# A change to a kernel

A Trainium2 kernel in raw Bass. Each change is traced through the code before it is run; then its result is given, and at the end why.

## The inputs

From the reference program:

~~~python
kernel_name = 'mk_gps_d2_gnn_r16_280b8b'
~~~

The reference program's inputs, by name, type and shape:

~~~text
x: float32 [3125, 256]
src: int32 [50000]
dst: int32 [50000]
edge_type_8: int32 [50000]
L0_gnn_W: float32 [8, 256, 256]
L0_gnn_attn_src: float32 [8, 32]
L0_gnn_attn_dst: float32 [8, 32]
L0_mix_W_qkv: float32 [256, 384]
L0_mix_W_out: float32 [128, 256]
L0_mix_b_out: float32 [256]
L0_ffn_Wr: float32 [256, 8]
L0_ffn_W1s: float32 [256, 1024]
L0_ffn_b1s: float32 [1024]
L0_ffn_W2s: float32 [1024, 256]
L0_ffn_b2s: float32 [256]
L0_ffn_W1p: float32 [8, 256, 1024]
L0_ffn_b1p: float32 [8, 1024]
L0_ffn_W2p: float32 [8, 1024, 256]
L0_ffn_b2p: float32 [8, 256]
L1_gnn_W1: float32 [256, 256]
L1_gnn_b1: float32 [256]
L1_gnn_W2: float32 [256, 256]
L1_gnn_att_src: float32 [256]
L1_gnn_att_dst: float32 [256]
L1_gnn_b2: float32 [256]
L1_mix_w_qkv: float32 [256, 768]
L1_mix_b_qkv: float32 [768]
L1_mix_norm_g: float32 [256]
L1_mix_norm_b: float32 [256]
L1_mix_w_fc1: float32 [256, 768]
L1_mix_b_fc1: float32 [768]
L1_mix_w_fc2: float32 [768, 256]
L1_mix_b_fc2: float32 [256]
L1_ffn_attention_mask: float32 [8, 1, 1, 256]
L1_ffn_wr: float32 [256, 1]
L1_ffn_br: float32 [1]
L1_ffn_w1: float32 [256, 1024]
L1_ffn_b1: float32 [1024]
L1_ffn_w2: float32 [1024, 256]
L1_ffn_b2: float32 [256]
~~~

## The kernel

This version passes the check below. Parts that the changes do not touch are left out, as marked.

~~~python
import itertools
from contextlib import ExitStack, contextmanager
import concourse.bass as bass
from concourse import mybir
ALU = mybir.AluOpType
ACT = mybir.ActivationFunctionType
AX = mybir.AxisListType
F32 = mybir.dt.float32
I32 = mybir.dt.int32
BF16 = mybir.dt.bfloat16
P = 128
N = 3125
D = 256
DC = D // P
NT = (N + P - 1) // P
NP = NT * P
# ... lines 17 to 21 left out
CH = 16
# ... lines 23 to 25 left out
def before(u, slots, unroll=U):
# ... lines 27 to 30 left out
def earlier(i, u, slots, unroll=U):
# ... lines 32 to 45 left out
def stage(nc, *names):
    here = next(STAGES)
    sems = [nc.alloc_semaphore(f"{n}_{here}") for n in names]
# ... lines 49 to 66 left out
    def sb(self, name, shape, dt=F32):
        return self.ctx.enter_context(self.nc.sbuf_tensor(name, shape, dt))
# ... lines 69 to 73 left out
        self.mean2, self.mean, self.gap, self.gap2, self.m2, self.var, self.sd, self.r0, self.r1, self.r2, self.r3, self.rs = (
            m.sb(tag + n, [P, NT]) for n in ("mean2", "mean", "gap", "gap2", "m2", "var", "sd", "r0", "r1", "r2", "r3", "rs"))
    def variance(self, dve, link, lo, many, made):
        of = slice(lo, lo + many)
        st = self.st[:, of, :]
        mean2, mean, gap, gap2, m2, var = (v[:, of] for v in (self.mean2, self.mean, self.gap, self.gap2, self.m2, self.var))
# ... lines 80 to 87 left out
        of = slice(lo, lo + many)
        var, r0, r1, r2, r3, rs = (v[:, of] for v in (self.var, self.r0, self.r1, self.r2, self.r3, self.rs))
# ... lines 90 to 98 left out
        def _(pool):
            pool.iota(c.iota[:], [[1, P]], 0, 0, allow_small_or_imprecise_dtypes=True)
            pool.iota(part[:], [[0, 1]], 0, 1, allow_small_or_imprecise_dtypes=True)
            pool.iota(c.head[:], [[P, DC], [-D0, H0]], 0, 1, allow_small_or_imprecise_dtypes=True)
            pool.iota(c.token[:], [[P, NT]], 0, 1, allow_small_or_imprecise_dtypes=True).then_inc(iotas, 1)
        @block.sync
        def _(sp):
            full = (NT - 1) * P
            sp.dma_start(x[:, 0:NT - 1, :], x_in[0:full].rearrange("(t p) d -> p t d", p=P)).then_inc(x_loaded, 16)
            sp.wait_ge(x_zeroed, 1)
            sp.dma_start(x[0:TAIL, NT - 1, :], x_in[full:N]).then_inc(x_loaded, 16)
            sp.wait_ge(x_loaded, 32)
# ... lines 111 to 128 left out
        self.iota = m.sb("iota", [P, P])
# ... lines 130 to 132 left out
        self.token = m.sb("token", [P, NT])
# ... lines 134 to 138 left out
def layer_norm(nc, tag, c, x, xnt, xn=None, gain=None, bias=None):
# ... lines 140 to 143 left out
        mean2, mean, gap, gap2, m2, var, vareps, sd, r0, r1, r2, r3, rs = (
            m.sb(tag + n, [P, NT]) for n in ("mean2", "mean", "gap", "gap2", "m2", "var", "vareps", "sd", "r0", "r1", "r2", "r3", "rs"))
# ... lines 146 to 228 left out
        def _(sp):
            sp.dma_start(w[:], a["L0_gnn_W"].rearrange("r o f -> (r o) f").rearrange("(q p) f -> p q f", p=P)).then_inc(w_loaded, 16)
            for s, n in enumerate(("attn_src", "attn_dst")):
                sp.dma_start(av[:, s, :], a["L0_gnn_" + n].rearrange("h d -> (h d)").rearrange("(k p) -> p k", p=P),
                             allow_slow_non_contiguous=True).then_inc(av_loaded, 16)
            sp.dma_start(cat[:, :, CK:CS], a["L0_mix_W_qkv"].rearrange("(k p) j -> p k j", p=P)[:, :, P:3 * P]).then_inc(kv_loaded, 16)
            sp.wait_ge(kv_loaded, 16)
        @block.vector
        def _(dve):
            dve.wait_ge(av_loaded, 32)
            for k in range(DC):
                for s in range(2):
                    dve.tensor_scalar(heads[:, k, s, :], c.head32[:, k, :], av[:, s, k:k + 1], None,
                                      ALU.mult).then_inc(blocked, 1)
# ... lines 243 to 276 left out
HALF = G // 2
# ... lines 278 to 281 left out
CHUNKS = [(lo, min(CH, G - lo)) for lo in range(0, G, CH)]
# ... lines 283 to 286 left out
        self.step = m.sb("e_step", [BH, 2, BLK])
        self.back = m.sb("e_back", [BH, 2, BLK])
        self.first = m.sb("e_first", [BH, 2, BLK])
        self.last = m.sb("e_last", [BH, 2, BLK])
# ... lines 291 to 299 left out
        self.same = m.sb("e_same", [1, G])
# ... lines 301 to 319 left out
        def _(dve):
            dve.memset(raw[:, 1, 1, :], FAR)
            dve.memset(raw[:, 0, 1, :], 0)
            dve.memset(raw[:, 2, 1, :], 0).then_inc(zeroed, 1)
# ... lines 324 to 329 left out
        def _(sp):
            sp.wait_ge(packed_up, 1)
            for h in range(2):
                sp.dma_start(packed[h * BH:(h + 1) * BH], pk[:, h, :]).then_inc(stored, 16)
            sp.wait_ge(stored, 32)
# ... lines 335 to 352 left out
        def _(pe):
            pe.matmul(total[:, 0:NT + 1], c.ones[0:BH, :], cnt[:], start=True, stop=True).then_inc(totalled, 1)
            for q, src in enumerate((rawf[:, 0], vrow)):
                for h in range(2):
                    for k in range(K2):
                        last = pe.transpose(turn[:, q, (h * K2 + k) * P:(h * K2 + k) * P + BH],
                                            src[:, h, k * P:(k + 1) * P], c.ident[0:BH, 0:BH])
                last.then_inc(block_turned, 1)
        @block.scalar
        def _(act):
            for q, dst in enumerate((e.block_src, e.block_row)):
                act.wait_ge(block_turned, q + 1)
                act.copy(dst[:].rearrange("p k (h b) -> p k h b", h=2),
                         turn[:, q, :].rearrange("p (h k b) -> p k h b", h=2, k=K2)[:, :, :, 0:BH]).then_inc(block_kept, 1)
# ... lines 367 to 400 left out
        row = m.sb("g_row", [P, 2], I32)
        below = m.sb("g_below", [P, 2, NB])
        got = m.sb("g_got", [HALF, 2, BLK], I32)
# ... lines 404 to 411 left out
        same = m.sb("g_same", [H0, NB])
        prev = m.sb("g_prev", [H0, NB])
        this = m.sb("g_this", [H0, NB])
        step = m.sb("g_step", [HALF, 2, BLK + 1])
# ... lines 416 to 422 left out
        def _(sp):
            sp.wait_ge(low_made, 1)
            for h in range(2):
                sp.dma_start(low_row[h * BH:(h + 1) * BH], low[:, h, :]).then_inc(rows_out, 16)
            sp.wait_ge(local_cast, 1)
            for h in range(2):
                sp.dma_start(local_row[h * HALF:(h + 1) * HALF], cast[:, h, :]).then_inc(rows_out, 16)
            sp.wait_ge(rows_out, 64)
# ... lines 431 to 588 left out
PARTS = 3
def several(nc, engine, row, lo, many, top, waited=False):
# ... lines 591 to 602 left out
VW = H0 * HW
# ... lines 604 to 616 left out
        landed, stored = (landed0, landed1, landed2), (stored0, stored1, stored2)
# ... lines 618 to 621 left out
        of = m.sb("p_of", [P, 2, K2, U, H0 * R0])
# ... lines 623 to 633 left out
        mo = m.sb("p_mo", [P, D])
        ring = m.ps("p_ring", [P, 4, 512])
# ... lines 636 to 646 left out
        def _(pool):
            pool.wait_ge(preset, 1)
            for v in range(UNITS):
                if v >= 2:
                    pool.wait_ge(picked, v - 1)
                pool.tensor_tensor(of[:, v % 2], rid[:].rearrange("p h r -> p (h r)").unsqueeze(1).unsqueeze(1).broadcast_to([P, K2, U, H0 * R0]),
                                   e.rel[:, :, v * U:(v + 1) * U].unsqueeze(3).broadcast_to([P, K2, U, H0 * R0]), ALU.subtract).then_inc(masked, 1)
        @block.sync
        def _(sp):
            sp.dma_start(wq[:], a["L0_mix_W_qkv"].rearrange("(k p) j -> p k j", p=P)[:, :, 0:P]).then_inc(loaded, 16)
            sp.dma_start(wo[:], a["L0_mix_W_out"]).then_inc(loaded, 16)
            units = local_row.rearrange("(b g) e -> b (g e)", g=U)
            for v in range(UNITS):
                if v >= NV:
                    sp.wait_ge(hot, v - NV + 1)
                sp.dma_start(brow[:, v % NV, :], units[v:v + 1].broadcast_to([P, BT * P])).then_inc(landed[v % NV], 16)
# ... lines 663 to 795 left out
        self.block, self.multiplied, self.kept = names
        self.xnt, self.w, self.mask, self.ring = xnt, w, mask, ring
        self.keys, self.vals, self.sc_src, self.sc = keys, vals, sc_src, sc
    def tiles(self, lo, hi):
        multiplied, kept, ring = self.multiplied, self.kept, self.ring
        @self.block.tensor
        def _(pe):
            for t in range(lo, hi):
                if t >= 2:
                    pe.wait_ge(kept, t - 1)
                for k in range(DC):
                    last = pe.matmul(ring[:, t % 2, 0:WIDE], self.xnt[:, k, t * P:(t + 1) * P], self.w[:, k, :], start=(k == 0), stop=(k == DC - 1))
                last.then_inc(multiplied, 1)
        @self.block.scalar
        def _(act):
            for t in range(lo, hi):
                act.wait_ge(multiplied, t + 1)
                act.activation(self.keys[:, t, :], ring[:, t % 2, 0:P], ACT.Identity, bias=self.mask[:, t:t + 1])
                act.copy(self.vals[:, t, :], ring[:, t % 2, P:2 * P])
                act.copy(self.sc_src[:, t, :], ring[:, t % 2, 2 * P:2 * P + R0 * H0])
                act.copy(self.sc[:, t, :], ring[:, t % 2, 2 * P + R0 * H0:WIDE]).then_inc(kept, 1)
# ... lines 817 to 832 left out
    step = 2
    steps = [(h, q) for h in range(2) for q in range(0, channels, step)]
    first = [(h, q, min(step, heads - q)) for h in range(2) for q in range(0, heads, step)]
    per = len(first) // 2
# ... lines 837 to 881 left out
        def _(act):
            for h in range(2):
                act.wait_ge(shifted, h + 1)
                act.activation(s[:, h], s[:, h], ACT.Exp, scale=-1.0).then_inc(exped, 1)
            for n, (h, q) in enumerate(steps):
                act.wait_ge(back_turned, n + 1)
                src = turn[:, n % 2, :].rearrange("p (j k g) -> p k g j", j=step, k=K2)
                act.copy(out[:, :, h * BH:(h + 1) * BH, q:q + step], src[:, :, 0:BH, :]).then_inc(back_kept, 1)
# ... lines 890 to 965 left out
        def _(pool):
            for b in range(NB):
                if b >= slots:
                    pool.wait_ge(freed, b - slots + 1)
                for k in range(K2):
                    pool.indirect_dma_start(rows[:, b % slots, k, :], None, table,
                                            bass.IndirectOffsetOnAxis(index[:, k, b:b + 1], 0)).then_inc(gathered[b % slots], 16)
        @block.sync
        def _(sp):
            for b in range(NB):
                sp.wait_ge(gathered[b % slots], 16 * K2 * (b // slots + 1))
                sp.sem_inc(ready, 1)
                if LAG <= b < NB - slots + LAG:
                    pairs = sp.value_load(e.upto[0:1, b - LAG:b - LAG + 1], min_val=1, max_val=G)
                    sp.wait_ge(weighted, pairs)
                    sp.sem_inc(freed, 1)
# ... lines 982 to 1055 left out
        self.xnt, self.x, self.act_func, self.weights = xnt, x, act_func, weights
        self.fb = weights[2].shape[1]
        steps = []
        for lo in range(0, NT, 2):
# ... lines 1060 to 1062 left out
        for i, step in enumerate(steps):
            self.due[6 + i * (G - 12) // len(steps)].append(step)
    def place(self, m, sems, up_ps):
        self.up, self.shaped, self.down, self.biased, self.added = sems
# ... lines 1067 to 1069 left out
        w1, b1, w2, b2 = self.weights
        for lo, many, f, t in self.due[n]:
# ... lines 1072 to 1090 left out
        w1, b1, w2, b2 = self.weights
        for lo, many, f, t in self.due[n]:
# ... lines 1093 to 1100 left out
        w1, b1, w2, b2 = self.weights
        for lo, many, f, t in self.due[n - 2] if n >= 2 else ():
# ... lines 1103 to 1110 left out
RING, FREE = 28, CH + LEAD
def attend(nc, c, e, xnt, x_in, dst, one, g, bo, table, acc):
# ... lines 1113 to 1115 left out
    first = {lo: pc for pc, (lo, m) in enumerate(CHUNKS)}
    step_of = {lo - LEAD + i: (pc, lo, m, i) for pc, (lo, m) in enumerate(CHUNKS) for i in range(LEAD + 1)}
    with Mem(nc) as m_, stage(nc, "cleared", "ready", "freed", "apart", "hot", "weighted", "multiplied", "summed",
# ... lines 1119 to 1155 left out
        def _(pool):
            for b in range(NB):
                if b >= RING:
                    pool.wait_ge(freed, b - RING + 1)
                for k in range(K2):
                    pool.indirect_dma_start(rows[:, b % RING, k, :], None, table,
                                            bass.IndirectOffsetOnAxis(e.block_row[:, k, b:b + 1], 0)).then_inc(gathered[b % RING], 16)
        @block.sync
        def _(sp):
            for b in range(NB):
                sp.wait_ge(gathered[b % RING], 16 * K2 * (b // RING + 1))
                sp.sem_inc(ready, 1)
                if FREE <= b < NB - RING + FREE:
                    pairs = sp.value_load(e.upto[0:1, b - FREE:b - FREE + 1], min_val=1, max_val=G)
                    sp.wait_ge(weighted, pairs)
                    sp.sem_inc(freed, 1)
# ... lines 1172 to 1300 left out
        def _(dve):
# ... lines 1302 to 1371 left out
            def weigh(n, b):
# ... lines 1373 to 1377 left out
                row = rows[:, bass.ds(b % RING, 1), :, 0:VW].squeeze(1)
# ... lines 1379 to 1397 left out
            blks, tiles = [], []
            for n in range(-LEAD, G + 2):
# ... lines 1400 to 1419 left out
                if n >= 2:
                    if (n - 2) % U == 0:
                        tiles = several(nc, mybir.EngineType.DVE, e.tile, n - 2, U, NT)
# ... lines 1423 to 1426 left out
        def _(pool):
            for t in tensors:
                pool.memset(t, 0.0)
NX = 8
TOP_BIG = 1.0e6
GM = 256
NS = NX
NBIG = 2 * N // GM
NG = NBIG + NS
NSLOT = NBIG * GM + NS * P
HALVES = NSLOT // P
assert (2 * N + NX * (P - 1)) // P <= HALVES and GM == 2 * P and NBIG == 3 * NS and NSLOT % (8 * P) == 0
def route_and_share(nc, c, acc, degree, xnt, x, xn, router, weights, loads, best, slots, expert, rows):
    w1, b1, w2, b2 = weights
# ... lines 1441 to 1447 left out
    half = chunk // 2
    with Mem(nc) as m, stage(nc, "router_loaded", "loaded", "divided", "joined", "stats", "varied", "preset", "rooted", "normed", "turned", "kept",
# ... lines 1450 to 1456 left out
        mo = Moments(m, "r_")
# ... lines 1458 to 1464 left out
        same = m.sb("r_same", [P, NT, NX])
        place = m.sb("r_place", [P, NT, NX])
        first = m.sb("r_first", [P, NT])
# ... lines 1468 to 1480 left out
        row = m.sb("pl_row", [P, 2, NT])
        spare = m.sb("pl_spare", [P, 2, NT])
# ... lines 1483 to 1492 left out
        def _(sp):
            sp.dma_start(wr[:], router, allow_slow_non_contiguous=True).then_inc(router_loaded, 16)
            for dst, of in loads:
                sp.dma_start(dst, of, allow_slow_non_contiguous=True).then_inc(loaded, 16)
# ... lines 1497 to 1546 left out
        def _(act):
# ... lines 1548 to 1561 left out
            for j in range(NT // U):
                for f in range(fb):
                    v = j * fb + f
                    act.wait_ge(up, v + 1)
                    if j and f == 0:
                        act.wait_ge(down, j * U)
                    act.activation(hid[:, f, :].rearrange("p (n t) -> p n t", n=2), up_ps[:, f % 2, :, 0:half],
                                   ACT.Gelu, bias=b1[:, f:f + 1]).then_inc(shaped, 1)
# ... lines 1570 to 1573 left out
        def _(pool):
            pool.memset(minus_half[:], -0.5).then_inc(preset, 1)
            pool.wait_ge(preset, 1)
            for g in range(NT // U):
# ... lines 1578 to 1584 stand in the diff
            done = [0]
            def link(ins):
                done[0] += 1
# ... lines 1588 to 1591 left out
            def add(t):
                dve.tensor_tensor(x[:, t, :], x[:, t, :], b2[:], ALU.add).then_inc(biased, 1)
                dve.wait_ge(biased, t + 1)
                dve.wait_ge(down, t + 1)
                dve.tensor_tensor(x[:, t, :], x[:, t, :], down_ps[:, t % 2, 0:D], ALU.add).then_inc(added, 1)
            def prepare(g):
                of = slice(g * U, (g + 1) * U)
                v = heads[:, of, :, 0:D0]
                dve.tensor_tensor(v, v, den[:, of, :].unsqueeze(3).broadcast_to([P, U, H0, D0]), ALU.mult).then_inc(divided, 1)
# ... lines 1601 to 1607 left out
                for t in range(g * U, (g + 1) * U):
                    dve.bn_stats(mo.st[:, t, :], x[:, t, :]).then_inc(stats, 1)
                dve.wait_ge(stats, (g + 1) * U)
                mo.variance(dve, link, g * U, U, varied)
# ... lines 1612 to 1618 stand in the diff
            link(dve.tensor_scalar(den[:], heads[:, :, :, D0], 1e-12, None, ALU.add))
            link(dve.reciprocal(den[:], den[:]))
            for g in range(3):
# ... lines 1622 to 1638 left out
            dve.tensor_tensor(logits[:], logits[:], wide(top[:]), ALU.subtract).then_inc(lowered, 1)
# ... lines 1640 to 1688 left out
                link(dve.tensor_tensor(mine[:, n], one[:, n], pos[:].rearrange("p e t -> p t e"), ALU.mult))
            link(dve.tensor_reduce(row[:], mine[:], AX.X, ALU.add))
            for n in range(2):
# ... lines 1692 to 1697 stand in the diff
                dve.memset(index[:, NBIG + j:NBIG + j + 2], float(NBIG + j // 2))
            link(dve.tensor_scalar(back[:], c.iota[:, 0:NX], -1.0, float(NS - 1), ALU.mult, ALU.add))
            link(dve.tensor_tensor(less[:], cum_pairs[:].unsqueeze(1).broadcast_to([P, NG, NX]),
# ... lines 1701 to 1705 left out
            dve.tensor_scalar(beyond[:], gid[:, NBIG:NG], float(NX), None, ALU.is_ge)
            link(dve.tensor_tensor(odd_gid[:], odd_gid[:], gid[:, NBIG:NG], ALU.subtract))
            link(dve.tensor_tensor(odd_gid[:], odd_gid[:], beyond[:], ALU.mult))
            link(dve.tensor_tensor(gid[:, NBIG:NG], gid[:, NBIG:NG], odd_gid[:], ALU.add))
            dve.tensor_scalar(expert[:], gid[:], float(NX - 1), None, ALU.min)
            for t in range(PLACED + 1, NT):
# ... lines 1712 to 1726 stand in the diff
            pool.indirect_dma_start(rows, bass.IndirectOffsetOnAxis(slots[:, n, t:t + 1], 0), xn[:, t, :], None).then_inc(scattered, 16)
    pool.wait_ge(scattered, 16 * 2 * NT)
# ... lines 1729 to 1748 stand in the diff
        turn = m.ps("x_turn", [P, DC, GM])
        up_ps = m.ps("x_up", [P, 3, 512])
        down_ps = m.ps("x_down", [P, 2, 512])
        @block.sync
        def _(sp):
            def load_first(i, v):
                b, at, lo, many = v % 2, *where(i, v)
                e = sp.value_load(expert[0:1, bass.ds(at, 1)], min_val=0, max_val=NX - 1)
# ... lines 1757 to 1789 stand in the diff
                b, many = v % 2, gt[v]
                pe.wait_ge(have_rows[b], (i * 2 + v // 2 + 1) * 16)
                pe.wait_ge(kept, i * 4 + v + 1)
                for k in range(DC):
                    for j in range(many):
                        last = pe.transpose(turn[:, k, j * P:(j + 1) * P], xr[:, b, j, k * P:(k + 1) * P], c.ident[:])
                last.then_inc(turned, 1)
            def body(i, more):
                for v in range(4):
# ... lines 1799 to 1801 left out
                    for f in range(fb):
                        pe.wait_ge(shaped, g * fb + f + 1 - before(f, 3, fb) + CREDIT)
# ... lines 1804 to 1806 left out
                        last.then_inc(up, 1)
# ... lines 1808 to 1811 left out
                    pe.wait_ge(shaped, (g + 1) * fb + CREDIT)
                    pe.wait_ge(second[b], (i * 2 + v // 2 + 1) * 32)
                    for j in range(gt[v]):
                        pe.wait_ge(out_made[1 - b], i * 2 + v // 2 + 1)
                        for f in range(fb):
                            last = pe.matmul(down_ps[:, j, 0:D], hid[:, f, j * P:(j + 1) * P], w2[:, b, f, :], start=(f == 0), stop=(f == fb - 1))
                        last.then_inc(down, 1)
# ... lines 1819 to 1823 left out
        def _(act):
# ... lines 1825 to 1828 left out
            def body(i, more):
                for v in range(4):
                    b, width = v % 2, gt[v] * P
                    for f in range(fb):
                        act.wait_ge(up, (i * 4 + v) * fb + f + 1)
                        act.activation(hid[:, f, 0:width], up_ps[:, f % 3, 0:width], ACT.Gelu, bias=b1[:, b, f:f + 1]).then_inc(shaped, 1)
# ... lines 1835 to 1838 left out
            act.sem_inc(kept, 1)
            act.sem_inc(shaped, CREDIT)
            keep_rows(0, 0)
            with act.Fori(0, NS - 1) as i:
                body(i, True)
            body(NS - 1, False)
# ... lines 1845 to 1859 stand in the diff
            block, loaded, cleared, chain, rooted, added, stats, varied, deviated, normed, turned, kept, multiplied, scaled, stored, *got):
        y = m.sb("je_y", [P, depth, 2, D])
        mo = Moments(m, "je_")
# ... lines 1863 to 1879 stand in the diff
            sp.wait_ge(stored, 16 * (NT // U))
        @block.vector
        def _(dve):
# ... lines 1883 to 1887 left out
            def normalise(lo):
# ... lines 1889 to 1893 left out
                for t in range(lo, lo + U):
                    dve.tensor_scalar(xn[:, t, :], x[:, t, :], mo.mean[:, t:t + 1], mo.rs[:, t:t + 1],
                                      ALU.subtract, ALU.mult).then_inc(normed, 1)
            dve.memset(h1[:, NT, :], 0.0).then_inc(cleared, 1)
            link(dve.tensor_scalar(deg[:], degree[:], 1.0, None, ALU.add))
            dve.wait_ge(rooted, 1)
            link(dve.reciprocal(r0[:], root[:]))
            link(dve.tensor_tensor(r1[:], r0[:], r0[:], ALU.mult))
            link(dve.tensor_tensor(r2[:], r1[:], deg[:], ALU.mult))
# ... lines 1903 to 1909 stand in the diff
                    dve.scalar_tensor_tensor(out=x[:, t, :], in0=y[:, t % depth, n, :], scalar=best[:, n, t:t + 1],
                                             in1=x[:, t, :], op0=ALU.mult, op1=ALU.add).then_inc(added, 1)
                dve.wait_ge(added, 2 * t + 2)
                dve.bn_stats(mo.st[:, t, :], x[:, t, :]).then_inc(stats, 1)
# ... lines 1914 to 1936 left out
        def _(act):
            def scale(t):
                act.wait_ge(multiplied, t + 1)
                act.activation(h1[:, t, :], prod[:, t % 3, 0:D], ACT.Identity, scale=dinv[:, t:t + 1]).then_inc(scaled, 1)
# ... lines 1941 to 1955 left out
    t1 = m.sb(tag + "w1", [P, DC, hidden])
# ... lines 1957 to 1966 left out
def mlp(nc, tag, c, xnt, x, act_func, weights, ride=None):
    w1, b1, w2, b2 = weights
    fb = w2.shape[1]
    chunk = U * P
    half = chunk // 2
# ... lines 1972 to 1976 left out
        up_ps = m.ps(tag + "up", [P, 2, 2, 512])
        down_ps = m.ps(tag + "down", [P, 2, 512])
# ... lines 1979 to 1996 left out
        def _(act):
            act.sem_inc(shaped, CREDIT)
            with act.Fori(0, NT // U) as j:
                for f in range(fb):
                    act.wait_ge(up, j * fb + f + 1)
                    act.activation(hid[:, f, :].rearrange("p (n t) -> p n t", n=2), up_ps[:, f % 2, :, 0:half],
                                   act_func, bias=b1[:, f:f + 1]).then_inc(shaped, 1)
# ... lines 2004 to 2021 left out
        def _(sp):
            for dst, src in pairs:
                sp.dma_start(dst, src, allow_slow_non_contiguous=True).then_inc(loaded, 16)
            sp.wait_ge(loaded, 16 * len(pairs))
# ... lines 2026 to 2030 left out
def score2(nc, c, e, att_target, own, local_row, low_row, s, source, banks, room):
# ... lines 2032 to 2037 left out
    with Mem(nc) as m, stage(nc, "hot", "low_hot", "matched", "low_matched", "scored", "masked", "picked", "low_scored", "high_made",
# ... lines 2039 to 2041 left out
        row, low = loads[0:3], loads[3:6]
# ... lines 2043 to 2067 left out
        def _(pe):
            for v in range(units):
# ... lines 2070 to 2078 left out
                if v < UNITS:
                    at = several(nc, mybir.EngineType.PE, e.tile, v * U, U, NT)
# ... lines 2081 to 2103 left out
        def _(act):
            for q in range(2):
                act.wait_ge(red_turned, q + 1)
                act.copy(red[:, q], turn[0:HALF, q, :].rearrange("p (h e) -> p h e", h=2)).then_inc(red_kept, 1)
            for q in range(2):
                act.wait_ge(chosen, q + 1)
                act.copy(s[:, :, q, :], pick[0:BH, q, :].rearrange("p (h e) -> p h e", h=2)).then_inc(s_kept, 1)
# ... lines 2111 to 2150 left out
        def _(sp):
            sp.dma_start(w2e[:, :, 0:D], w2.rearrange("(k p) d -> p k d", p=P)).then_inc(loaded, 16)
            for s, v in enumerate((att_src, att_dst)):
                sp.dma_start(att[:, s, :], row_of(v).broadcast_to([P, D])).then_inc(loaded, 16)
        @block.vector
        def _(dve):
            dve.wait_ge(loaded, 48)
            for s in range(2):
                dve.tensor_tensor(tmp[s][:], w2e[:, :, 0:D], att[:, s, :].unsqueeze(1).broadcast_to([P, DC, D]), ALU.mult).then_inc(multiplied, 1)
            for s in range(2):
                dve.wait_ge(multiplied, s + 1)
                dve.tensor_reduce(w2e[:, :, D + s], tmp[s][:], AX.X, ALU.add)
# ... lines 2163 to 2217 left out
        def _(act):
            for t in range(NT):
                act.wait_ge(turned, t + 1)
                if t >= 3:
                    act.wait_ge(multiplied, t - 2)
                act.activation(ht[:, t % 3, :], turn[:, t % 2, 0:D], ACT.Relu).then_inc(relued, 1)
        @block.sync
        def _(sp):
            for lo in range(0, NT, U):
                sp.wait_ge(kept, lo + U)
                sp.dma_start(table[lo * P:(lo + U) * P].rearrange("(t p) d -> p t d", p=P), out[:, lo:lo + U, 0:D]).then_inc(stored, 16)
            sp.wait_ge(stored, 16 * (NT // U))
H1, D1 = 4, 64
def convolve_and_mix(nc, c, e, xnt, wqkv, bkv, bq, table, acc, x, gain, shift, wqt, g):
# ... lines 2232 to 2242 left out
    with Mem(nc) as m, stage(nc, "ready", "freed", "apart", "hot", "multiplied", "summed", "kv_made", "kv_kept", "in_context",
# ... lines 2244 to 2252 left out
        mean2, mean, gap, gap2, m2, var, vareps, sd, r0, r1, r2, r3, rs = (
            m.sb("cm_" + n, [P, NT]) for n in ("mean2", "mean", "gap", "gap2", "m2", "var", "vareps", "sd", "r0", "r1", "r2", "r3", "rs"))
# ... lines 2255 to 2268 left out
        ring = m.ps("cm_ring", [P, 2, 512])
# ... lines 2270 to 2273 left out
        def _(pool):
            for b in range(NB):
                if b >= SLOTS:
                    pool.wait_ge(freed, b - SLOTS + 1)
                for k in range(K2):
                    pool.indirect_dma_start(rows[:, b % SLOTS, k, :], None, table,
                                            bass.IndirectOffsetOnAxis(e.block_src[:, k, b:b + 1], 0)).then_inc(gathered[b % SLOTS], 16)
        @block.sync
        def _(sp):
            for b in range(NB):
                sp.wait_ge(gathered[b % SLOTS], 16 * K2 * (b // SLOTS + 1))
                sp.sem_inc(ready, 1)
                if LAG <= b < NB - SLOTS + LAG:
                    pairs = sp.value_load(e.upto[0:1, b - LAG:b - LAG + 1], min_val=1, max_val=G)
                    sp.wait_ge(multiplied, pairs)
                    sp.sem_inc(freed, 1)
# ... lines 2290 to 2393 left out
        def _(dve):
# ... lines 2395 to 2400 left out
            for n in range(G):
# ... lines 2402 to 2466 left out
                if n % U == 0:
                    tiles = several(nc, mybir.EngineType.DVE, e.tile, n, U, NT)
# ... lines 2469 to 2474 left out
def finish(nc, c, acc, table, degree, bias, x, xnt, router, mlp_in, w, cnt, gate):
    fb = 8
    half = U * P // 2
# ... lines 2478 to 2488 left out
    with Mem(nc) as m, stage(nc, "fetched0", "fetched1", "router_loaded", "mlp_loaded", "copied", "chain", "joined", "divided",
# ... lines 2490 to 2498 left out
        mo = Moments(m, "fi_")
# ... lines 2500 to 2502 left out
        w1 = m.sb("fi_w1", [P, DC, fb * P])
# ... lines 2504 to 2516 left out
        def _(sp):
            def fetch(g):
                sp.dma_start(h[:, g % 2], table[g * U * P:(g + 1) * U * P].rearrange("(t p) d -> p t d", p=P)).then_inc(fetched[g % 2], 16)
# ... lines 2520 to 2531 left out
        def _(pool):
# ... lines 2533 to 2541 left out
            for q, (lo, hi) in enumerate(chunks):
                tiles = min(4, NT - 4 * q)
# ... lines 2544 to 2626 left out
        def _(dve):
# ... lines 2628 to 2635 left out
            def count(t):
                if t == 0:
                    dve.wait_ge(padded, 2)
                    dve.wait_ge(wide_kept, len(chunks))
                    for q in range(len(chunks)):
                        tiles = min(4, NT - 4 * q)
# ... lines 2642 to 2647 left out
            def prepare(g, *between):
                of = [(u, g * U + u) for u in range(U)]
# ... lines 2650 to 2706 left out
def select_top(nc, c, w, cnt, gate, y, x, out):
    with Mem(nc) as m, stage(nc, "chain", "turned", "added", "stored") as (block, chain, turned, added, stored):
        low, cand, ind, scan, excl, pos, pos2, early, less, tie, sel = (
            m.sb("k_" + n, [P, NT]) for n in ("low", "cand", "ind", "scan", "excl", "pos", "pos2", "early", "less", "tie", "sel"))
        best = m.sb("k_best", [P, 1])
# ... lines 2712 to 2728 left out
        def _(dve):
# ... lines 2730 to 2753 left out
            for t in range(NT):
                dve.scalar_tensor_tensor(out=x[:, t, :], in0=y[:, t, :], scalar=gate[:, t, 0:1], in1=x[:, t, :],
                                         op0=ALU.mult, op1=ALU.add).then_inc(added, 1)
        @block.sync
        def _(sp):
            full = NT - U
            for lo in range(0, full, U):
                sp.wait_ge(added, lo + U)
                sp.dma_start(out[lo * P:(lo + U) * P].rearrange("(t p) d -> p t d", p=P), x[:, lo:lo + U, :]).then_inc(stored, 16)
            sp.wait_ge(added, NT)
            sp.dma_start(out[full * P:(NT - 1) * P].rearrange("(t p) d -> p t d", p=P), x[:, full:NT - 1, :]).then_inc(stored, 16)
            sp.dma_start(out[(NT - 1) * P:N], x[0:TAIL, NT - 1, :]).then_inc(stored, 16)
            sp.wait_ge(stored, (full // U + 2) * 16)
def add(nc, x, y):
    with stage(nc, "added") as (block, added):
        @block.gpsimd
        def _(pool):
            pool.tensor_tensor(x[:], x[:], y[:], ALU.add)
def program(nc, a, out):
# ... lines 2773 to 2780 stand in the diff
    with Mem(nc) as m:
        c = Consts(m)
        x = m.sb("x", [P, NT, D])
        xnt_all = m.sb("xnt", [P, DC, NP])
        xnt = xnt_all[:]
        e = Edges(m)
        degree = m.sb("degree", [P, NT])
        best = m.sb("best", [P, 2, NT])
        slots = m.sb("slots", [P, 2, NT], I32)
        expert = m.sb("expert", [P, NG], I32)
        with Mem(nc) as m0:
# ... lines 2792 to 2795 left out
            spare = x[:].rearrange("p t d -> p (t d)")
            dst = spare[:, 0:K2 * G * H0].rearrange("p (k g h) -> p k g h", k=K2, h=H0)
            one = spare[:, K2 * G * H0:K2 * G * H0 + 2 * BT * P].rearrange("p (b k u q) -> p b k u q", b=2, k=K2, u=U)
            with Mem(nc) as m1:
                target = m1.sb("target0", [P, NT + 1, PARTS, R0 * H0], BF16)
# ... lines 2801 to 2804 left out
                with Mem(nc) as m2:
# ... lines 2806 to 2822 left out
                    with together(nc):
                        totalled, block_kept = turn_blocks(nc, c, rawf, vrow, cnt, e, total, turn)
                        with stage(nc, "multiplied", "front_kept") as names:
                            front = Front(nc, names, xnt, cat[:, :, CK:CEND], c.mask, ring, keys, vals, sc_src, sc)
                        front.tiles(0, AHEAD)
                        joints = find_groups(nc, c, raw, rawf, e, packed, local_row, low_row, total, turn, totalled, block_kept)
                        front.tiles(AHEAD, NT)
                        spread_joints(nc, e, *joints)
                project0(nc, c, a, e, xnt, cat, keys, vals, sc_src, sc, rest, target, values, local_row, dst, g)
# ... lines 2832 to 2838 stand in the diff
        with Mem(nc) as m0:
            run_experts(nc, c, expert_in, expert_out, expert, *(a["L0_ffn_" + n] for n in ("W1p", "b1p", "W2p", "b2p")), 1024)
            dinv = m0.sb("dinv", [P, NT])
            bias2 = m0.sb("bias2", [P, D])
            shared = m0.sb("xn1_acc2", [P, (NT + 1) * (D + 2)])
            xn = shared[:, 0:NT * D].rearrange("p (t d) -> p t d", d=D)
            target = m0.sb("target2", [P, NT + 1, PARTS, 2], BF16)
            own = m0.sb("own2", [P, PARTS, NT], BF16)
            weights, loads = mlp_weights(m0, "ff1_", 768, *(a["L1_mix_" + n] for n in ("w_fc1", "b_fc1", "w_fc2", "b_fc2")))
            with Mem(nc) as m1:
                h1 = m1.sb("h1", [P, NT + 1, D])
# ... lines 2850 to 2852 left out
                with Mem(nc) as m2:
# ... lines 2854 to 2858 left out
                    with Mem(nc) as m3:
                        w1 = m3.sb("gw1", [P, DC, D])
                        with together(nc):
# ... lines 2862 to 2868 stand in the diff
                    with together(nc):
                        fold_scores(nc, w2e, a["L1_gnn_W2"], a["L1_gnn_att_src"], a["L1_gnn_att_dst"], (wqt, g))
                        load(nc, (bias1[:], row_of(a["L1_gnn_b1"]).broadcast_to([P, D])),
                             (bias2[:], row_of(a["L1_gnn_b2"]).broadcast_to([P, D])), *loads)
                        convolve_and_mix(nc, c, e, xnt, wqkv, bkv, bq, rows1, h1, xn, gain, shift, wqt, g)
# ... lines 2874 to 2876 left out
            with Mem(nc) as m1:
# ... lines 2878 to 2882 left out
                with together(nc):
                    made = score2(nc, c, e, target, own, local_row, low_row, s2, source, banks, shared)
# ... lines 2885 to 2914 left out
~~~

## The check

Each version is built for the chip and then run in the instruction-level simulator with its race detector on. The run must end, and the outputs must be finite and agree with the reference within bounds. A version can fail by a data race, a semaphore race, a deadlock, NaN or inf, wrong values, a read of memory that it has not written, or a refusal by the build. The simulator fills memory that was never written with NaN and refuses most reads of bytes that still belong to an earlier tile. The race detector takes semaphore waits and drains, with what follows from them, as order. Queue order serves between TensorE's matmuls and transposes, except in the row-tile case below; on another engine it does not order a compute instruction's write after an earlier compute instruction's read, whatever the distance. It also counts as data races, when nothing orders them, two engines on one PSUM bank and 32-partition quadrant, reads included; two matmuls from different row tiles of one tiling mode into one bank and quadrant; and two Pool instructions in which different Q7 cores both read or both write the same 16 partitions, the cores being counted from each operand's start partition. A wait on an engine's compute instruction covers its earlier compute instructions. Most reads of SBUF or PSUM bytes last written under another tensor's name are refused, padding included.

## Change 1, to the kernel above

~~~diff
--- before.py
+++ after.py
@@ -1578,7 +1578,7 @@
                 of = slice(g * U, (g + 1) * U)
                 pool.wait_ge(varied, g + 1)
                 pool.tensor_tensor(mo.r0[:, of], mo.var[:, of], minus_half[:], ALU.pow).then_inc(rooted, 1)
-            pool.wait_ge(placed, 1)
+            pool.wait_ge(placed, 3)
             scatter_tokens(pool, xn, slots, rows, scattered)
         @block.vector
         def _(dve):
@@ -1612,7 +1612,7 @@
                 dve.wait_ge(rooted, g + 1)
                 mo.refine(dve, link, g * U, U)
                 for t in range(g * U, (g + 1) * U):
-                    dve.tensor_scalar(xn[:, t, :], x[:, t, :], mo.mean[:, t:t + 1], mo.rs[:, t:t + 1],
+                    dve.tensor_scalar(xn[:, t, 0:D], x[:, t, :], mo.mean[:, t:t + 1], mo.rs[:, t:t + 1],
                                       ALU.subtract, ALU.mult).then_inc(normed, 1)
             heads = acc[:, 0:NT, 0:VW].rearrange("p t (h w) -> p t h w", w=HW)
             dve.tensor_copy(degree[:], acc[:, 0:NT, VW])
@@ -1692,6 +1692,8 @@
                 link(dve.tensor_tensor(row[:, n], row[:, n], spare[:, n], ALU.subtract))
                 link(dve.tensor_tensor(row[:, n], row[:, n], c.valid[:], ALU.mult))
                 link(dve.tensor_tensor(row[:, n], row[:, n], spare[:, n], ALU.add))
+            dve.tensor_scalar(xn[:, :, D], c.token[:], 1.0, None, ALU.add).then_inc(placed, 1)
+            dve.tensor_copy(xn[:, :, D + 1], row[:, 0]).then_inc(placed, 1)
             dve.tensor_copy(slots[:], row[:]).then_inc(placed, 1)
             dve.tensor_copy(index[:, 0:NBIG], c.iota[:, 0:NBIG])
             for j in range(0, NS, 2):
@@ -1712,15 +1714,16 @@
                 add(t)
 def zero_rows(nc, rows, out_rows):
     with Mem(nc) as m, stage(nc, "zeroed", "stored") as (block, zeroed, stored):
-        z = m.sb("z_z", [P, 8, D])
+        z = m.sb("z_z", [P, 8, D + 2])
         @block.gpsimd
         def _(pool):
             pool.memset(z[:], 0.0).then_inc(zeroed, 1)
             pool.wait_ge(zeroed, 1)
             for q in range(NSLOT // (8 * P)):
                 pool.dma_start(rows[q * 8 * P:(q + 1) * 8 * P].rearrange("(k p) d -> p k d", p=P), z[:]).then_inc(stored, 16)
-            pool.dma_start(out_rows[NSLOT:].rearrange("(k p) d -> p k d", p=P), z[:, 0:2]).then_inc(stored, 16)
-            pool.wait_ge(stored, 16 * (NSLOT // (8 * P) + 1))
+            for n in range(1, 3):
+                pool.dma_start(out_rows[n * NP - P:n * NP], z[:, 0, 0:D]).then_inc(stored, 16)
+            pool.wait_ge(stored, 16 * (NSLOT // (8 * P) + 2))
 def scatter_tokens(pool, xn, slots, rows, scattered):
     for n in range(2):
         for t in range(NT):
@@ -1729,20 +1732,25 @@
 def run_experts(nc, c, rows, out_rows, expert, w1p, b1p, w2p, b2p, hidden):
     fb = hidden // P
     gt = (2, 2, 2, 1)
+    tiles = [sum(gt[b::2]) for b in range(2)]
     def where(i, v):
         if v < 3:
             return i * 3 + v, (i * 3 + v) * GM, 2
         return i + NBIG, i * P + NBIG * GM, 1
-    with Mem(nc) as m, stage(nc, "loaded0", "loaded1", "second0", "second1", "turned", "kept", "up", "shaped", "down", "out0", "out1",
+    with Mem(nc) as m, stage(nc, "loaded0", "loaded1", "second0", "second1", "turned", "kept", "up", "shaped", "down", "numbered", "located", "addressed", "out0", "out1",
                              "stored0", "stored1", "rows0", "rows1") as (
-            block, loaded0, loaded1, second0, second1, turned, kept, up, shaped, down, out0, out1, stored0, stored1, rows0, rows1):
+            block, loaded0, loaded1, second0, second1, turned, kept, up, shaped, down, numbered, located, addressed, out0, out1, stored0, stored1, rows0, rows1):
         loaded, second, out_made, stored = (loaded0, loaded1), (second0, second1), (out0, out1), (stored0, stored1)
         have_rows = (rows0, rows1)
         w1 = m.sb("x_w1", [P, 2, DC, hidden])
         w2 = m.sb("x_w2", [P, 2, fb, D])
         b1 = m.sb("x_b1", [P, 2, fb])
         b2 = m.sb("x_b2", [P, 2, D])
-        xr = m.sb("x_xr", [P, 2, 2, D])
+        xr = m.sb("x_xr", [P, 2, 2, D + 2])
+        number = m.sb("x_number", [P, HALVES])
+        nowhere = m.sb("x_nowhere", [P, 1])
+        first, used, at, place = (m.sb("x_" + n, [P, 2, 2]) for n in ("first", "used", "at", "place"))
+        target = m.sb("x_target", [P, 2, 2], I32)
         xt = m.sb("x_xt", [P, 2, DC, GM])
         hid = m.sb("x_hid", [P, fb, GM])
         y = m.sb("x_y", [P, 2, 2, D])
@@ -1757,33 +1765,40 @@
                 sp.dma_start(xr[:, b, 0:many], rows[bass.ds(lo, many * P)].rearrange("(k p) d -> p k d", p=P)).then_inc(have_rows[b], 16)
                 sp.dma_start(w1[:, b], w1p[e].rearrange("(k p) f -> p k f", p=P)).then_inc(loaded[b], 16)
                 sp.dma_start(b1[:, b], b1p[e].rearrange("(k p) -> p k", p=P), allow_slow_non_contiguous=True).then_inc(loaded[b], 16)
-            def load_second(i, v):
+            def load_second(i, v, made):
                 b, at, lo, many = v % 2, *where(i, v)
                 e = sp.value_load(expert[0:1, bass.ds(at, 1)], min_val=0, max_val=NX - 1)
+                if made is not None:
+                    sp.wait_ge(out_made[b], made)
                 sp.dma_start(w2[:, b], w2p[e].rearrange("(k p) f -> p k f", p=P)).then_inc(second[b], 16)
                 sp.dma_start(b2[:, b], b2p[e].rearrange("(a d) -> a d", a=1).broadcast_to([P, D])).then_inc(second[b], 16)
-            def save(i, v):
-                b, at, lo, many = v % 2, *where(i, v)
-                sp.wait_ge(out_made[b], i * 2 + v // 2 + 1 + b)
-                sp.dma_start(out_rows[bass.ds(lo, many * P)].rearrange("(k p) d -> p k d", p=P), y[:, b, 0:many]).then_inc(stored[b], 16)
             def turn_over(i, v):
+                sp.wait_ge(addressed, i * 4 + v + 1)
                 sp.wait_ge(shaped, (i * 4 + v + 1) * fb + CREDIT)
                 load_first(i + v // 2, (v + 2) % 4)
-                save(i, v)
-                load_second(i + v // 2, (v + 2) % 4)
+                load_second(i + v // 2, (v + 2) % 4, i * 2 + v // 2 + 1 + v % 2)
             for b in range(2):
-                sp.sem_inc(stored[b], 16)
                 load_first(0, b)
-                load_second(0, b)
+                load_second(0, b, None)
             with sp.Fori(0, NS - 1) as i:
                 for v in range(4):
                     turn_over(i, v)
             for v in range(2):
                 turn_over(NS - 1, v)
-            for v in range(2, 4):
-                save(NS - 1, v)
+        @block.gpsimd
+        def _(pool):
+            pool.iota(number[:], [[P, HALVES]], 0, 1, allow_small_or_imprecise_dtypes=True)
+            pool.iota(nowhere[:], [[0, 1]], 2 * NP, 1, allow_small_or_imprecise_dtypes=True).then_inc(numbered, 1)
+            def scatter(i, v):
+                b = v % 2
+                pool.wait_ge(out_made[b], i * 2 + v // 2 + 1 + b)
+                for j in range(gt[v]):
+                    pool.indirect_dma_start(out_rows, bass.IndirectOffsetOnAxis(target[:, b, j:j + 1], 0), y[:, b, j, :], None).then_inc(stored[b], 16)
+            for i in range(NS):
+                for v in range(4):
+                    scatter(i, v)
             for b in range(2):
-                sp.wait_ge(stored[b], 16 * (2 * NS + 1))
+                pool.wait_ge(stored[b], 16 * NS * tiles[b])
         @block.tensor
         def _(pe):
             def turn_rows(i, v):
@@ -1845,15 +1860,36 @@
         @block.vector
         def _(dve):
             dve.sem_inc(out_made[1], 1)
-            with dve.Fori(0, NS) as i:
+            dve.wait_ge(numbered, 1)
+            def body(i, begun):
                 for v in range(4):
-                    b = v % 2
-                    dve.wait_ge(stored[b], (i * 2 + v // 2 + 1) * 16)
-                    for j in range(gt[v]):
+                    b, many = v % 2, gt[v]
+                    of = slice(0, many)
+                    half = (i * 3 + v) * 2 if v < 3 else i + 2 * NBIG
+                    step = (i * 4 + v) * 4
+                    token, home = xr[:, b, of, D], xr[:, b, of, D + 1]
+                    dve.wait_ge(have_rows[b], (i * 2 + v // 2 + 1) * 16)
+                    if begun or v >= 2:
+                        dve.wait_ge(stored[b], i * (16 * tiles[b]) + 16 * (v // 2) * gt[b])
+                    dve.tensor_tensor(first[:, b, of], home, number[:, bass.ds(half, many)], ALU.is_equal).then_inc(located, 1)
+                    dve.tensor_scalar(used[:, b, of], token, 0.0, None, ALU.is_gt)
+                    dve.tensor_scalar(at[:, b, of], token, float(NP - 1), nowhere[:, 0:1], ALU.add, ALU.subtract).then_inc(located, 1)
+                    dve.wait_ge(located, step + 2)
+                    dve.scalar_tensor_tensor(out=at[:, b, of], in0=first[:, b, of], scalar=float(-NP), in1=at[:, b, of],
+                                             op0=ALU.mult, op1=ALU.add).then_inc(located, 1)
+                    dve.wait_ge(located, step + 3)
+                    dve.tensor_tensor(place[:, b, of], at[:, b, of], used[:, b, of], ALU.mult).then_inc(located, 1)
+                    dve.wait_ge(located, step + 4)
+                    dve.tensor_scalar(target[:, b, of], place[:, b, of], nowhere[:, 0:1], None, ALU.add).then_inc(addressed, 1)
+                    dve.wait_ge(addressed, i * 4 + v + 1)
+                    for j in range(many):
                         dve.wait_ge(down, i * sum(gt) + sum(gt[0:v]) + j + 1)
                         last = dve.tensor_tensor(y[:, b, j, :], down_ps[:, j, 0:D], b2[:, b, :], ALU.add)
                     last.then_inc(out_made[b], 1)
-def join_experts(nc, c, x, slots, best, out_rows, degree, dinv, w1, w1_in, xn, xnt, h1, table):
+            body(0, False)
+            with dve.Fori(1, NS) as i:
+                body(i, True)
+def join_experts(nc, c, x, best, out_rows, degree, dinv, w1, w1_in, xn, xnt, h1, table):
     depth = 4
     with Mem(nc) as m, stage(nc, "loaded", "cleared", "chain", "rooted", "added", "stats", "varied", "deviated", "normed", "turned", "kept",
                              "multiplied", "scaled", "stored", *(f"got{s}" for s in range(depth))) as (
@@ -1863,17 +1899,17 @@
         deg, root, r0, r1, r2, r3 = (m.sb("je_d" + n, [P, NT]) for n in ("deg", "root", "r0", "r1", "r2", "r3"))
         turn = m.ps("je_turn", [P, 2, 512])
         prod = m.ps("je_prod", [P, 3, 512])
-        @block.gpsimd
-        def _(pool):
-            for t in range(NT):
-                if t >= depth:
-                    pool.wait_ge(added, 2 * (t - depth + 1))
-                for n in range(2):
-                    pool.indirect_dma_start(y[:, t % depth, n, :], None, out_rows,
-                                            bass.IndirectOffsetOnAxis(slots[:, n, t:t + 1], 0)).then_inc(got[t % depth], 16)
         @block.sync
         def _(sp):
+            by_tile = out_rows[0:2 * NP].rearrange("(n t p) d -> t p n d", n=2, p=P)
+            def fetch(t):
+                sp.dma_start(y[:, t % depth], by_tile[t]).then_inc(got[t % depth], 16)
+            for t in range(depth):
+                fetch(t)
             sp.dma_start(w1[:], w1_in).then_inc(loaded, 16)
+            for t in range(depth, NT):
+                sp.wait_ge(added, 2 * (t - depth + 1))
+                fetch(t)
             for lo in range(0, NT, U):
                 sp.wait_ge(scaled, lo + U)
                 sp.dma_start(table[lo * P:(lo + U) * P].rearrange("(t p) d -> p t d", p=P), h1[:, lo:lo + U, :]).then_inc(stored, 16)
@@ -1903,7 +1939,7 @@
             link(dve.tensor_scalar(r3[:], r2[:], -0.5, 1.5, ALU.mult, ALU.add))
             link(dve.tensor_tensor(dinv[:], r0[:], r3[:], ALU.mult))
             for t in range(NT):
-                dve.wait_ge(got[t % depth], 32 * (t // depth + 1))
+                dve.wait_ge(got[t % depth], 16 * (t // depth + 1))
                 for n in range(2):
                     if n:
                         dve.wait_ge(added, 2 * t + 1)
@@ -2773,8 +2809,8 @@
     packed = nc.dram_tensor("packed", [NB, BLK], I32).ap()
     local_row = nc.dram_tensor("local_row", [G, BLK], BF16).ap()
     low_row = nc.dram_tensor("low_row", [NB, BLK], BF16).ap()
-    expert_in = nc.dram_tensor("expert_in", [NSLOT + 2 * P, D], F32).ap()
-    expert_out = nc.dram_tensor("expert_out", [NSLOT + 2 * P, D], F32).ap()
+    expert_in = nc.dram_tensor("expert_in", [NSLOT + 2 * P, D + 2], F32).ap()
+    expert_out = nc.dram_tensor("expert_out", [2 * NP + P, D], F32).ap()
     rows1 = nc.dram_tensor("rows1", [NP, D], F32).ap()
     rows2 = nc.dram_tensor("rows2", [NP, D], F32).ap()
     values = nc.dram_tensor("values0", [R0 * NP, RW], F32).ap()
@@ -2832,7 +2868,7 @@
             with Mem(nc) as m1:
                 acc0 = m1.sb("acc0", [P, NT + 1, VW + 1])
                 attend(nc, c, e, xnt, a["x"], dst, one, g, bo, values, acc0[:])
-                xn = m1.sb("xn0", [P, NT, D])
+                xn = m1.sb("xn0", [P, NT, D + 2])
                 weights, loads = mlp_weights(m1, "ff0_", 1024, *(a["L0_ffn_" + n] for n in ("W1s", "b1s", "W2s", "b2s")))
                 route_and_share(nc, c, acc0, degree, xnt, x, xn, a["L0_ffn_Wr"].rearrange("(k p) e -> p k e", p=P), weights, loads,
                                 best, slots, expert, expert_in)
@@ -2862,7 +2898,7 @@
                             load(nc, (wqkv[:], a["L1_mix_w_qkv"].rearrange("(k p) j -> p k j", p=P)),
                                  (bkv[:], row_of(a["L1_mix_b_qkv"][D:3 * D])), (bq[:], columns_of(a["L1_mix_b_qkv"][0:D])),
                                  (gain[:], columns_of(a["L1_mix_norm_g"])), (shift[:], columns_of(a["L1_mix_norm_b"])))
-                            join_experts(nc, c, x, slots, best, expert_out, degree, dinv, w1,
+                            join_experts(nc, c, x, best, expert_out, degree, dinv, w1,
                                          a["L1_gnn_W1"].rearrange("(k p) d -> p k d", p=P), xn, xnt, h1, rows1)
                     wqt = m2.sb("wqt1", [P, DC, D])
                     g = m2.sb("g1", [P, DC, D])
~~~

### Trace

1. Hunks in order.
- Router stage: Pool waits `placed` 3 instead of 1. `xn` writes narrow to `0:D`. DVE fills columns D and D+1 of `xn`.
- `zero_rows`: `z` becomes D+2 wide; the last tile of each half of `out_rows` is zeroed.
- `run_experts`: new semaphores `numbered`, `located`, `addressed`; new tiles `number`, `nowhere`, `first`, `used`, `at`, `place`, `target`; wider `xr`. The `save` DMAs become Pool scatters, and DVE computes their targets.
- `join_experts`: Pool gathers become SP loads; `got` counts 16 per tile.
- `program`: new shapes of `expert_in`, `expert_out` and `xn0`; calls drop `slots`.

2. Router columns. `row[:, 0]` gets its final value through a `link(...)` before the copies. The three `placed` increments all come from DVE, and a wait for 3 needs all three. DVE's earlier `xn` tiles are covered as earlier instructions. The scatter moves `xn[:, t, :]`, 258 wide, into `expert_in`, also 258 wide. The source is fully written.

3. Zeroing. NP = 3200, NT = 25, NBIG = 6250 // 256 = 24, NSLOT = 24·256 + 8·128 = 7168. There are 7 row DMAs plus 2, and the wait is 16·9. Rows 3072..3199 and 6272..6399 are zeroed, which hold the 75 padded tokens of each half. Real tokens 0..3124 must be written by the scatters. Are all 6400 rows that the join reads then defined? That depends on the targets.

4. Target arithmetic. `number` holds 128·h + p, and `half` is 2·(3i+v), or 48+i for the single group. The maxima are 47 and 55, and HALVES is 56, so the slice stays in bounds. Row `lo + k*P + p` is slot 128·(half+k)+p, so `home` equals `number` exactly for the first choice. `at` = token+1+3199−(6400+p) = token−3200−p. A first choice subtracts 3200 more. Multiplying by `used` and adding 6400+p gives token for a first choice, token+3200 for a second, and 6400+p for an empty slot. `expert_out` has 6528 rows, so all are in bounds, and step 3's question closes: every real token lands in both halves.

5. DVE chain. Each `v` adds 4 to `located` (first, at, combined, place), and `step` is 4·(4i+v). The waits step+2, +3 and +4 match. `used` has no increment, but the later increment of `at` covers it. `addressed` rises once per v and is waited on before `y` is written. Inputs are fp32 in SBUF starting at partition 0, and `nowhere` is a per-partition scalar, which is legal.

6. Reuse of `xr`. Could `load_first` overwrite token columns that DVE still reads? SP waits `addressed` i·4+v+1, which follows those reads, and `shaped` covers PE's transposes as before. That closes it.

7. Reuse of `y` and `target`. `tiles` = [4, 3]. At i=0, v=2 DVE waits `stored[0]` 32, two scatters. At v=3 it waits 32 on `stored[1]`. At i=1 the waits are 64 and 48 for v=0 and 1. At i=7, v=3 it is 7·48+32 = 368. The next scatter on that semaphore is issued only after DVE's later `out_made`, so no stray increment can meet the wait. Pool's final waits are 512 and 384, which match.

8. Waiting cycles. SP at v needs `addressed` v, `shaped` v, then `out_made` v. DVE at v needs rows v (loaded by turn-over v−2), `stored` v−2 and `down` v. PE needs `out_made` v−1. Pool needs only `out_made`. `out_made[1]` still begins at 1, matching the `+ b`. Every dependence points backwards. `load_second` waits for `out_made[b]`, after which `w2` and `b2` have been read.

9. Scatter destinations in DRAM. Can two scatters that nothing orders name one row? Real tokens go to distinct rows. Empty slots all go to 6400+p, so any two empty slots on the same partition, in whichever halves, share a row. Within one DMA the p differ, so it is clean.

10. Order between scatters. `for j in range(gt[v])` issues j=0 and j=1 with no wait between. For v and v+1, Pool waits `out_made[b]` of v+1; DVE before that waited `stored` of v−1 only, on the same b. So scatter v+1 may be issued while v is in flight. Scatters v and v+2 are ordered through `stored`. The Trainium skill's DMA page says two DMAs through one engine or queue are not ordered and that the completion semaphore is the ordering available. Pool queue order therefore does not help.

11. Do such slots meet? 7168 slots hold 6250 tokens, leaving 918 empty. An expert's last half normally leaves its high partitions empty, and unclaimed halves are empty throughout. Single groups are scattered at v=3, one per i, directly beside pair groups v=2 of the same i and v=0 of the next. A single empty at p=127 beside a pair whose second half is also empty there writes row 6527 twice, unordered. A wholly unused pair writes all 128 rows twice in its own j=0 and j=1. The routing lines that fix the layout are partly left out, so the exact pair is unproved, but with 918 empty slots a meeting is likely. Row contents there are never read, so values do not suffer; the conflict is write against write.

12. The older `scatter_tokens` also leaves its 50 scatters unordered, but to distinct slots, and `expert_in` keeps 2·P spare rows, enough for a distinct spare row per copy and partition. Its passing therefore does not cover repeated rows. The page's warning on repeated indices within one DMA does not apply; the overlap here is between DMAs.

13. Join. `by_tile[t]` is [128, 2, 256], matching `y[:, t % depth]`. Tiles 0..3 load freely. Tile 4 waits `added` 2, and tile 24 waits 42, the completion of tile 20, the last user of that slot. `got` gives 16 per use, and DVE waits 16·(t//4+1). `w1` is issued after four fetches, and table stores after all fetches; the printed fetch path waits only on `added`, which DVE raises from `got`. No cycle appears.

14. Weighing. Addresses, counts, reuse and space (a few hundred bytes) hold. The one fault found is the shared dump rows 6400+p written by scatters in flight together. It depends on the routing having adjacent empty slots, and on the detector following indirect rows in DRAM. The forecast is a data race on `expert_out`, with a pass if no such overlap is seen.

Verdict before the run: it fails with a data race (chance of passing: 40 in 100).

### Result

The version failed with a data race.

~~~text
RaceCondition: Single-core race (core 0)
WRITE(expert_out) without proper synchronization with prior op WRITE(expert_out) that updates stored0_14 to 64, but this WRITE only waited on stored0_14 >= 32 since its last clear or decrement (57 increments before that are not counted). Both are SDMA packets (numbered per (queue, engine) ring, over the whole run, in the order their producers registered them): prior is packet #458 on SWDGE queue 0 (qPoolDynamic) engine 8; current is packet #459 on SWDGE queue 0 (qPoolDynamic) engine 8: same ring (engine 8), but no packet from #458 up to (not including) #459 carries DMB or WB, and a bit on the  [cut]
Prior Instruction I-26927 :  PL DMACopy out=[dt.float32@expert_out_set:[[256, 6528], [1, 256]]] in=[dt.float32@x_y_set+256:[[1024, 128], [1, 256]], dt.int32@x_target_set+1:[[4, 128], [1, 1]], R[Pool_last_index_26925]] queue=qPoolDynamic mode=Copy oob_is_err=True cce_op=AluOpType.bypass single_packet=False ant_dge_precooked=False  update:S[stored0_14]+=16
Current Instruction I-26931 :  PL DMACopy out=[dt.float32@expert_out_set:[[256, 6528], [1, 256]]] in=[dt.float32@x_y_set+512:[[1024, 128], [1, 256]], dt.int32@x_target_set+2:[[4, 128], [1, 1]], R[Pool_last_index_26929]] queue=qPoolDynamic mode=Copy oob_is_err=True cce_op=AluOpType.bypass single_packet=False ant_dge_precooked=False  update:S[stored1_14]+=16
~~~

## Trying a fix

Steps 9 to 11 found it: packet #458 belongs to the pair scatter `v=2, j=1` (`stored0_14` to 64), #459 to the single `v=3, j=0`. Each buffer and `j` needs its own dump rows; uses two steps apart are already ordered through `stored`.

~~~diff
--- before.py
+++ after.py
@@ -1749,5 +1749,5 @@
         xr = m.sb("x_xr", [P, 2, 2, D + 2])
         number = m.sb("x_number", [P, HALVES])
-        nowhere = m.sb("x_nowhere", [P, 1])
+        nowhere = m.sb("x_nowhere", [P, 4])
         first, used, at, place = (m.sb("x_" + n, [P, 2, 2]) for n in ("first", "used", "at", "place"))
         target = m.sb("x_target", [P, 2, 2], I32)
@@ -1789,5 +1789,5 @@
         def _(pool):
             pool.iota(number[:], [[P, HALVES]], 0, 1, allow_small_or_imprecise_dtypes=True)
-            pool.iota(nowhere[:], [[0, 1]], 2 * NP, 1, allow_small_or_imprecise_dtypes=True).then_inc(numbered, 1)
+            pool.iota(nowhere[:], [[P, 4]], 2 * NP, 1, allow_small_or_imprecise_dtypes=True).then_inc(numbered, 1)
             def scatter(i, v):
                 b = v % 2
@@ -1874,5 +1874,6 @@
                     dve.tensor_tensor(first[:, b, of], home, number[:, bass.ds(half, many)], ALU.is_equal).then_inc(located, 1)
                     dve.tensor_scalar(used[:, b, of], token, 0.0, None, ALU.is_gt)
-                    dve.tensor_scalar(at[:, b, of], token, float(NP - 1), nowhere[:, 0:1], ALU.add, ALU.subtract).then_inc(located, 1)
+                    dve.scalar_tensor_tensor(out=at[:, b, of], in0=token, scalar=float(NP - 1), in1=nowhere[:, 2 * b:2 * b + many],
+                                             op0=ALU.add, op1=ALU.subtract).then_inc(located, 1)
                     dve.wait_ge(located, step + 2)
                     dve.scalar_tensor_tensor(out=at[:, b, of], in0=first[:, b, of], scalar=float(-NP), in1=at[:, b, of],
@@ -1881,5 +1882,7 @@
                     dve.tensor_tensor(place[:, b, of], at[:, b, of], used[:, b, of], ALU.mult).then_inc(located, 1)
                     dve.wait_ge(located, step + 4)
-                    dve.tensor_scalar(target[:, b, of], place[:, b, of], nowhere[:, 0:1], None, ALU.add).then_inc(addressed, 1)
+                    for j in range(many):
+                        last = dve.tensor_scalar(target[:, b, j:j + 1], place[:, b, j:j + 1], nowhere[:, 2 * b + j:2 * b + j + 1], None, ALU.add)
+                    last.then_inc(addressed, 1)
                     dve.wait_ge(addressed, i * 4 + v + 1)
                     for j in range(many):
@@ -2811,5 +2814,5 @@
     low_row = nc.dram_tensor("low_row", [NB, BLK], BF16).ap()
     expert_in = nc.dram_tensor("expert_in", [NSLOT + 2 * P, D + 2], F32).ap()
-    expert_out = nc.dram_tensor("expert_out", [2 * NP + P, D], F32).ap()
+    expert_out = nc.dram_tensor("expert_out", [2 * NP + 4 * P, D], F32).ap()
     rows1 = nc.dram_tensor("rows1", [NP, D], F32).ap()
     rows2 = nc.dram_tensor("rows2", [NP, D], F32).ap()
~~~

Empty slots now go to 6400 + 128·(2b + j) + p, at most 6911 of 6912 rows, so scatters in flight together share no row. Real targets are unchanged, since the same `nowhere` value is subtracted and added back. `located` and `addressed` keep their counts, and `nowhere` grows by 12 bytes per partition. The risk left is a fault behind the race in the join or the left-out routing lines. Chance of passing: 87 in 100.

The patched version passed the check.

The pass confirms that separate dump rows per buffer and `j` remove the race; the patched version was not run on a chip. It cures the fault: the scatters keep their order and overlap, and only the rows named by empty slots change. It gives up no part of the change; it adds 384 rows to `expert_out`, 12 bytes per partition to `nowhere` and a second `target` instruction for each pair group. No other printed place needs mending. The five hunks were tested together only.

## Why change 1 failed

The Trainium skill's DMA page gives the rule: the completion semaphore, not the queue, orders a DMA's write after an earlier DMA's write. Before the change `save` wrote a separate row range for each group, so its unordered stores could not meet.

On a chip the values would survive: the join reads only `out_rows[0:2 * NP]`, so the contested rows are never read. Only the checker objects.

The trace in hindsight. The forecast was right. Steps 9 to 11 decided it and hold: one dump row per partition, scatters of neighbouring groups unordered, and the `v` 2 and `v` 3 neighbours singled out. Step 11 rested on left-out routing lines for which slots are empty; the result settles that neighbouring groups did meet. Step 14's doubt whether the detector follows indirect rows is settled too: the patched version keeps the same unordered scatters, changes the rows that empty slots name, and passes. The meeting of `j` 0 and `j` 1 inside one unused pair was not the reported pair; the patched version's separate rows for each `j` remove it as well.

To carry over. When plain stores to separate row ranges are turned into indirect scatters issued without waits between them, check that every index is unique across all scatters in flight, dump rows for empty slots included, even where nothing reads those rows.
